# A change to a kernel

A Trainium2 kernel in raw Bass. Each change is traced through the code before it is run; then its result is given, and at the end why.

## The inputs

The reference program's inputs, by name, type and shape:

~~~text
x: float32 [2048, 128]
adj: float32 [2048, 2048]
L0_gnn_W: float32 [128, 128]
L0_gnn_bias: float32 [128]
L0_gnn_b: float32 [1]
L0_ffn_gate_w: float32 [128, 16]
L0_ffn_gate_b: float32 [16]
L0_ffn_w1: float32 [16, 128, 256]
L0_ffn_w2: float32 [16, 128, 256]
L0_ffn_w3: float32 [16, 256, 128]
L1_gnn_W1: float32 [64, 128]
L1_gnn_W2: float32 [64, 64]
L1_gnn_W3: float32 [64, 128]
L1_gnn_U1: float32 [2, 128, 128]
L1_gnn_U2: float32 [2, 128, 128]
L1_gnn_ln_g: float32 [128]
L1_gnn_ln_b: float32 [128]
L1_ffn_Wr: float32 [128, 8]
L1_ffn_br: float32 [8]
L1_ffn_W1: float32 [8, 128, 256]
L1_ffn_b1: float32 [8, 256]
L1_ffn_W2: float32 [8, 256, 128]
L1_ffn_b2: float32 [8, 128]
L1_ffn_gamma: float32 [128]
L1_ffn_beta: float32 [128]
~~~

## The kernel

This version passes the check below. Parts that the changes do not touch are left out, as marked.

~~~python
import math
from contextlib import ExitStack
import concourse.bass as bass
from concourse import mybir
ALU = mybir.AluOpType
ACT = mybir.ActivationFunctionType
F32 = mybir.dt.float32
BF16 = mybir.dt.bfloat16
I32 = mybir.dt.int32
U32 = mybir.dt.uint32
AX_X = mybir.AxisListType.X
P = 128
N = 2048
D = 128
NT = N // P
CH = 512
NC = N // CH
# ... lines 18 to 39 left out
def build(nc, x, adj, L0_gnn_W, L0_gnn_bias, L0_gnn_b, L0_ffn_gate_w, L0_ffn_gate_b, L0_ffn_w1,
# ... lines 41 to 43 left out
    with ExitStack() as ctx:
# ... lines 45 to 48 left out
        adjT = sb("adjT", [P, NT, N], BF16)
# ... lines 50 to 61 left out
        ones = sb("ones", [P, P])
        hacc = sb("hacc", [P, NT, D])
# ... lines 64 to 67 left out
        bank = ctx.enter_context(nc.psum_tensor("bank", [P, 8, CH], F32))
# ... lines 69 to 98 left out
        def transpose_in(pe, src, ready, value, done, banks=(4, 5, 6, 7)):
            if ready is not None:
                pe.wait_ge(ready, value)
            for c, b in enumerate(banks):
# ... lines 103 to 138 left out
        E, H = L0_ffn_w1.shape[0], L0_ffn_w1.shape[2]
# ... lines 140 to 154 left out
        parts = sb("parts", [P, 3, NT, D], BF16)
        room, at = parts[:, :, :, :].rearrange("p k t d -> p (k t d)").bitcast(F32), [0]
# ... lines 157 to 169 left out
        cum = part((NT + 1) * E).rearrange("p (t e) -> p t e", t=NT + 1)
# ... lines 171 to 186 left out
        tail = hacc[:, :, :].rearrange("p t d -> p (t d)")[:, 0:2 * W]
# ... lines 188 to 211 left out
        def pair_of(jp, c):
            return adjT[:, 2 * jp:2 * jp + 2, c * CH:(c + 1) * CH]
        def two(ap):
            return ap.rearrange("p (k n) -> p k n", k=2)
        with nc.Block() as block:
# ... lines 217 to 252 left out
            def _(pool):
# ... lines 254 to 266 left out
                nc.gpsimd.memset(ones[:, :], 1.0).then_inc(consts, 1)
# ... lines 268 to 276 left out
                nc.gpsimd.affine_select(out=upper, in_=ones[:, :], compare_op=ALU.is_gt, fill=0.0, base=0,
                                        pattern=[[1, P]], channel_multiplier=-1).then_inc(b_upper, 1)
                nc.gpsimd.memset(cum[:, 0, :], 0.0).then_inc(b_upper, 1)
# ... lines 280 to 303 left out
            def _(dve):
# ... lines 305 to 320 left out
                def add(c, p):
# ... lines 322 to 328 left out
                    elif p > 1:
# ... lines 330 to 360 left out
                def gate(c):
# ... lines 362 to 382 left out
                    for t in range(ts.start, ts.stop):
                        w = nc.vector.tensor_tensor(cum[:, t + 1, :], cum[:, t, :], ohs[:, t, :], ALU.add)
# ... lines 385 to 478 left out
                ch.link(nc.vector.tensor_tensor_scan(tab[:, LAST_, :], ones[:, 0:E], tab[:, BLOCKS, :], 0.0, ALU.mult,
# ... lines 480 to 523 left out
            def _(act):
# ... lines 525 to 541 left out
                def exp_of(c):
                    ts = slice(c * TPC, (c + 1) * TPC)
                    act.wait_ge(l21, c + 1)
                    nc.scalar.activation(gsm[:, 1, ts], gsm[:, 0, ts], ACT.Exp).then_inc(e21, 1)
# ... lines 546 to 557 left out
                for q in range(NQ):
# ... lines 559 to 567 left out
                    nc.scalar.activation(e2[:, q % EB, :], e1[:, q % 2, :], ACT.Exp, scale=8.0).then_inc(exp_done, 1)
# ... lines 569 to 595 left out
                def take_xT(m):
                    act.wait_ge(t_done, m + 1)
                    if m >= 2:
                        act.wait_ge(h_done, m - 1)
                    nc.scalar.activation(xsT[:, m % 2, :], bank[:, m % 2, 0:SB], ACT.Copy).then_inc(t_out, 1)
# ... lines 601 to 621 left out
                take_xT(0)
                for m in range(MB):
                    if m + 1 < MB:
                        take_xT(m + 1)
# ... lines 626 to 636 left out
            def _(pe):
# ... lines 638 to 656 left out
                def score(q):
# ... lines 658 to 662 left out
                    for k in range(2):
                        jt = 2 * p + k
                        mm = nc.tensor.matmul(bank[:, 2 * (q % 2) + k, :], xnT[:, jt * P:(jt + 1) * P],
                                              xnT[:, c * CH:(c + 1) * CH], start=True, stop=True)
                    mm.then_inc(s_done, 1)
                def gather(q):
# ... lines 669 to 676 left out
                    for k in range(2):
                        jt = 2 * p + k
                        mm = nc.tensor.matmul(bank[:, 4 + c % 2, :], xn[:, jt, :], pm[:, q % 4, k * CH:(k + 1) * CH],
                                              start=(jt == 0), stop=(jt == NT - 1))
                    mm.then_inc(pm_used, 1)
                def finish(c):
# ... lines 683 to 685 left out
                    for t in range(TPC):
                        for k in range(2):
                            mm = nc.tensor.matmul(bank[:, 7, t:t + 1], acc[:, k * CH + t * P:k * CH + (t + 1) * P],
                                                  ones[:, 0:1], start=(k == 0), stop=(k == 1))
# ... lines 690 to 710 left out
                def rank(c):
# ... lines 712 to 718 left out
                    mm = nc.tensor.matmul(bank[:, 7, P:P + TPC * E], ones[:, :], flat(cum, c * TPC, (c + 1) * TPC),
                                          start=False, stop=True)
                    if last:
                        mm = nc.tensor.matmul(bank[:, 7, P + TPC * E:P + (TPC + 1) * E], ones[:, :], cum[:, NT, :],
# ... lines 723 to 733 left out
                for q in range(NQ):
# ... lines 735 to 737 left out
                    if q == 5:
                        pe.wait_ge(ld_g, 32)
                        pe.wait_ge(consts, 2)
                        nc.tensor.matmul(bank[:, 7, 0:E], ones[:, :], gatew, start=True, stop=True).then_inc(csum_done, 1)
# ... lines 742 to 763 left out
                for c in range(NC):
                    for jt in range(NT):
                        mm = nc.tensor.matmul(bank[0:1, c, :], onesb[:, 0:1], adjT[:, jt, c * CH:(c + 1) * CH],
                                              start=(jt == 0), stop=(jt == NT - 1))
                    mm.then_inc(rsum_done, 1)
                for t in range(NT):
                    pe.wait_ge(rsum_out, t // TPC + 1)
                    mm = nc.tensor.matmul(bank[:, 4, t:t + 1], kk[0:1, t * P:(t + 1) * P], ones[0:1, 0:1],
# ... lines 772 to 818 left out
        G = 2
        NG = NT // G
        GW = G * P
        NSEG = (8, 16)
        ROUNDS = (4, 5)
# ... lines 824 to 841 left out
        low = hacc[:, :, :].rearrange("p t d -> p (t d)")
# ... lines 843 to 853 left out
        cum = sb("cum", [P, G, 8 * max(ROUNDS)])
# ... lines 855 to 877 left out
        (c_ld, c_ldg, c_wt, c_wt_out, c_xn, c_xT, c_xT_v, c_xT_a, c_kk, c_kk_v, c_kk_a, c_qq, c_qq_v, c_qq_a, c_id,
# ... lines 879 to 881 left out
        (l_done, nm_ready, p_ready, m_ready, f_ready, flags_up, flags_sum, tq_done, mt_out, pv_done, rx_done, rx_added,
         xa_out, ab_done, ab_rest, ab_part, ab_mid, ab_fin, w_done, sp_done, sp_part, tried, found, u_done, u_act, u_dve,
         add_done) = names(
            "c", "l_done", "nm_ready", "p_ready", "m_ready", "f_ready", "flags_up", "flags_sum", "tq_done", "mt_out",
            "pv_done", "rx_done", "rx_added", "xa_out", "ab_done", "ab_rest", "ab_part", "ab_mid",
            "ab_fin", "w_done", "sp_done", "sp_part",
            "tried", "found", "u_done", "u_act", "u_dve", "add_done")
        KB = ((4, 5, 6, 7), (0, 1, 2, 3))
        QB = ((0, 1, 2, 3), (0, 4, 5, 6))
# ... lines 891 to 897 stand in the diff
            b = 4 + 2 * (q % 2)
            return bank[:, b:b + 2, :].rearrange("p b (t k d) -> p (b t) k d", t=2, k=STEPS)
# ... lines 900 to 906 left out
        b2all = hacc[:, 0:ED, :]
        gam, bet, dbr = hacc[:, ED, :], hacc[:, ED + 1, :], hacc[:, ED + 2, :]
        b1all = hacc[:, ED + 3, 0:ED * HCD].rearrange("p (e c) -> p e c", e=ED)
        wr, brb = hacc[:, ED + 4, 0:ED], hacc[:, ED + 4, ED:2 * ED]
        r8 = hacc[:, ED + 5, 0:80].rearrange("p (k e) -> p k e", k=10)
        meanb = hacc[:, ED + 6, :]
# ... lines 913 to 933 left out
        with nc.Block() as block:
# ... lines 935 to 965 left out
            def _(pool):
# ... lines 967 to 969 left out
                nc.gpsimd.affine_select(out=negb[:, :], in_=negb[:, :], compare_op=ALU.not_equal, fill=-1.0, base=0,
                                        pattern=[[-1, P]], channel_multiplier=1).then_inc(c_id, 1)
# ... lines 972 to 975 left out
                for t in range(NT):
                    d = adjT[:, t, t * P:(t + 1) * P]
                    nc.gpsimd.tensor_tensor(d, d, identb[:, :], ALU.add).then_inc(c_id, 1)
# ... lines 979 to 981 left out
                    return bt[:, k, s:s + 1]
                def BI(k, s):
# ... lines 984 to 990 stand in the diff
                    nc.gpsimd.tensor_tensor(B(B_B, s), B(B_Y, s), B(B_R1, s), ALU.subtract)
                    nc.gpsimd.tensor_scalar(B(B_TG, s), BI(B_TG, s), 1.0 / SLOPE, None, ALU.mult)
                    pool.drain()
                    nc.gpsimd.tensor_scalar(B(B_U, s), BI(B_B, s), -1.0 / SLOPE, ONE + FIRST * OCTAVE, ALU.mult, ALU.add)
                    pool.drain()
                    nc.gpsimd.tensor_tensor(B(B_U, s), B(B_U, s), B(B_TG, s), ALU.add)
                    pool.drain()
                    nc.gpsimd.tensor_scalar(B(B_V, s), B(B_U, s), ONE, ONE - 9.5 * OCTAVE, ALU.min, ALU.max)
# ... lines 999 to 1005 stand in the diff
                    nc.gpsimd.tensor_tensor(B(B_Y, s), B(B_C, s), B(B_T2, s), ALU.mult)
                    nc.gpsimd.tensor_scalar(B(B_C, s), B(B_C, s), -1.0, N + 0.5, ALU.mult, ALU.add)
                    pool.drain()
                    nc.gpsimd.tensor_tensor(B(B_B, s), B(B_Y, s), B(B_R2, s), ALU.subtract)
                    nc.gpsimd.tensor_scalar(BI(B_C, s), BI(B_C, s), -1.0, 2.0 * ONE, ALU.mult, ALU.add)
                    pool.drain()
                    nc.gpsimd.tensor_scalar(B(B_U, s), BI(B_B, s), -1.0 / SLOPE, None, ALU.mult)
                    nc.gpsimd.tensor_scalar(B(B_C, s), B(B_C, s), REACH * OCTAVE, None, ALU.mult)
                    pool.drain()
                    nc.gpsimd.tensor_tensor(B(B_TG, s), B(B_TG, s), B(B_C, s), ALU.add)
                    pool.drain()
                    nc.gpsimd.tensor_tensor(B(B_U, s), B(B_U, s), B(B_TG, s), ALU.add)
                    pool.drain()
# ... lines 1019 to 1024 stand in the diff
                        after_second(g, s)
            @block.vector
            def _(dve):
# ... lines 1028 to 1039 left out
                def take_xT(n, c):
                    dve.wait_ge(c_xT, n * NC + c + 1)
                    nc.vector.tensor_copy(chunk_of(xnT, c), bank[:, c, :]).then_inc(c_xT_v, 1)
                def take_kk(n, c):
                    dve.wait_ge(c_kk, n * NC + c + 1)
                    nc.vector.tensor_copy(chunk_of(kk, c), bank[:, KB[n][c], :]).then_inc(c_kk_v, 1)
                def take_qq(n, c):
                    dve.wait_ge(c_qq, n * NC + c + 1)
                    nc.vector.tensor_copy(chunk_of(qq, c), bank[:, QB[n][c], :]).then_inc(c_qq_v, 1)
                take_xT(0, 0)
                take_xT(0, 2)
# ... lines 1051 to 1060 stand in the diff
                    dve.wait_ge(ab_part, 2 * q + 2)
                    nc.vector.tensor_tensor(rows4(r1s[:, q % 2, :]), ab_of(q)[:, :, 1, :], parts[:, 0, q * TPC:(q + 1) * TPC, :],
# ... lines 1063 to 1126 left out
                def add_pv(g):
# ... lines 1128 to 1130 left out
                    if not PV_FIRST[g]:
                        dve.wait_ge(rx_added, G * (g + 1))
                    for s in range(G):
                        nc.vector.scalar_tensor_tensor(
                            out=h[:, g * G + s, :], in0=bank[:, 7, s * P:(s + 1) * P],
# ... lines 1136 to 1142 stand in the diff
                        t = g * G + s
# ... lines 1144 to 1155 stand in the diff
                    dve.wait_ge(add_done, G * (g + 1))
                    dve.wait_ge(rx_added, G * (g + 1))
                    for s in range(G):
                        op(nc.vector.bn_stats(stats[:, g * G + s, :], h[:, g * G + s, :]))
                def group(n, g):
# ... lines 1161 to 1168 left out
                        dve.wait_ge(tq_done, gg * 4 * G)
                    if n and g == 1:
# ... lines 1171 to 1177 stand in the diff
                                out=lowg, in0=prob[:, b, s, :], scalar=bt[:, B_TB + b, s:s + 1], in1=prob[:, b, s, :],
                                op0=ALU.is_le, op1=ALU.mult, accum_out=S1(Q_, s)))
                            since(v)
                            for j in range(NSEG[n]):
                                vc = op(nc.vector.max(cg[:, s, 8 * j:8 * j + 8], lowg[:, j * SEG:(j + 1) * SEG]))
# ... lines 1183 to 1189 stand in the diff
                        op(nc.vector.tensor_scalar(S(FH), Z[:, b, :], -TOP_P, None, ALU.mult))
                    fh = ch.n
# ... lines 1192 to 1204 left out
                    for s in range(G):
                        since(got[s])
                        v = op(nc.vector.tensor_tensor_scan(cum[:, s, 0:R8], ones[:, 0:R8], top[:, s, 0:R8],
                                                            S1(FH, s), ALU.mult, ALU.add))
                    since(v)
                    v = op(nc.vector.tensor_tensor(cum[:, :, 0:R8], cum[:, :, 0:R8], top[:, :, 0:R8], ALU.is_ge))
                    since(v)
                    TV = tv[:, :, 0:R8]
                    v = op(nc.vector.scalar_tensor_tensor(out=TV, in0=cum[:, :, 0:R8], scalar=4.0, in1=top[:, :, 0:R8],
                                                          op0=ALU.mult, op1=ALU.add))
                    since(v)
                    vV = op(nc.vector.tensor_reduce(S(V_), TV, AX_X, ALU.min))
                    if n == 0 and g + 1 < NG:
# ... lines 1218 to 1225 stand in the diff
                    if n:
                        for s in range(G):
                            v = op(nc.vector.scalar_tensor_tensor(
                                out=tv[:, s, 0:R8], in0=top[:, s, 0:R8], scalar=S1(V_, s), in1=cum[:, s, 0:R8],
# ... lines 1230 to 1241 left out
                        for s in range(G):
                            since(e[s])
                            op(nc.vector.match_replace(mk[:, s, :N // 2 - 1:-1], eq8[:, 1, s, :],
                                                       prob[:, b, s, :N // 2 - 1:-1], 0.0))
                            since(f[s])
# ... lines 1247 to 1254 stand in the diff
                    for s in range(G):
                        if n:
# ... lines 1257 to 1264 left out
                    since(v)
                    nc.vector.scalar_tensor_tensor(out=fl[:, G:2 * G], in0=Z[:, b, :], scalar=TOP_P * (1 + SLACK),
# ... lines 1267 to 1274 stand in the diff
                            if RXG[k] == g:
                                add_rx(k)
# ... lines 1277 to 1285 left out
                    v = op(nc.vector.scalar_tensor_tensor(out=S(EM), in0=Z[:, b, :], scalar=1e-12, in1=S(SM),
                                                          op0=ALU.mult, op1=ALU.max))
# ... lines 1288 to 1293 stand in the diff
                rest(1)
                row_max(0, 1, 0)
# ... lines 1296 to 1307 left out
                for c in range(1, NC):
                    take_qq(n, c)
# ... lines 1310 to 1313 left out
                def xa_quad(p):
                    dve.wait_ge(u_done, 2 * p + 1)
# ... lines 1316 to 1329 stand in the diff
                    if g >= 2:
                        stats_of(g - 2)
# ... lines 1332 to 1363 left out
                nc.vector.tensor_scalar(meanb, ones[:, :], one[15], 1.0 / N, ALU.mult, ALU.mult).then_inc(d_meanb, 1)
# ... lines 1365 to 1423 left out
                    ch.link(nc.vector.tensor_tensor(y[:, ts, :], y[:, ts, :], bcast(gam.unsqueeze(1), b3), ALU.mult))
                    nc.vector.tensor_tensor(res[:, ts, :], res[:, ts, :], y[:, ts, :], ALU.add).then_inc(d_out, 1)
# ... lines 1426 to 1431 stand in the diff
                act.wait_ge(c_wt, 2)
                nc.scalar.activation(raw2[0:DA, DA:2 * DA], bank[0:DA, 5, 0:DA], ACT.Copy).then_inc(c_wt_out, 1)
# ... lines 1434 to 1439 left out
                def take_xT(n, c):
                    act.wait_ge(c_xT, n * NC + c + 1)
                    nc.scalar.activation(chunk_of(xnT, c), bank[:, c, :], ACT.Copy).then_inc(c_xT_a, 1)
                def take_kk(n, c):
                    act.wait_ge(c_kk, n * NC + c + 1)
                    nc.scalar.activation(chunk_of(kk, c), bank[:, KB[n][c], :], ACT.Copy).then_inc(c_kk_a, 1)
                def take_qq(n, c):
                    act.wait_ge(c_qq, n * NC + c + 1)
                    nc.scalar.activation(chunk_of(qq, c), bank[:, QB[n][c], :], ACT.Copy).then_inc(c_qq_a, 1)
# ... lines 1449 to 1456 stand in the diff
                    act.wait_ge(nm_ready, gg * G + s + 1)
                    if gg >= 2:
                        act.wait_ge(f_ready, gg - 1)
                    if n == 0:
                        nc.scalar.activation(cand[:, b, s, :], cand[:, b, s, :], ACT.Exp, bias=negm[:, b, s:s + 1])
                    nc.scalar.activation(prob[:, b, s, :], bank[:, 0:4, :].rearrange("p b n -> p (b n)"), ACT.Exp,
                                         bias=negm[:, b, s:s + 1], accum_out=Z[:, b, s:s + 1]).then_inc(p_ready, 1)
                def below(g, s, k):
# ... lines 1465 to 1475 stand in the diff
                                         accum_out=bt[:, 2 * k + B_R1, s:s + 1])
                    nc.scalar.activation(waste[:, s, 1, :], prob[:, b, s, :], ACT.Sign, bias=t, scale=-1.0,
                                         accum_out=bt[:, 2 * k + B_S1, s:s + 1]).then_inc(tried, 1)
                def copy_MT(n, g, k):
                    gg = n * NG + g
                    s, q = divmod(k, 4)
                    act.wait_ge(tq_done, gg * 4 * G + k + 1)
                    if k == 0 and gg:
                        act.wait_ge(pv_done, G * gg)
                    nc.scalar.activation(MT[:, 4 * q:4 * q + 4, s * P:(s + 1) * P],
                                         bank[:, 5 + q % 2, :].rearrange("p (j i) -> p j i", j=4),
                                         ACT.Copy).then_inc(mt_out, 1)
                def take_ab(q):
                    act.wait_ge(ab_done, q + 1)
                    nc.scalar.activation(hacc[:, q * TPC:(q + 1) * TPC, :], ab_of(q)[:, :, 0, :], ACT.Copy
                                         ).then_inc(ab_part, 1)
                    nc.scalar.activation(parts[:, 0, q * TPC:(q + 1) * TPC, :], ab_of(q)[:, :, 1, :], ACT.Copy
                                         ).then_inc(ab_part, 1)
                def second(q):
                    act.wait_ge(ab_rest, q + 1)
                    nc.scalar.activation(parts[:, 1, q * TPC:(q + 1) * TPC, :].rearrange("p t d -> p (t d)"),
# ... lines 1497 to 1503 stand in the diff
                        nc.scalar.activation(parts[:, j, q * TPC:(q + 1) * TPC, :].rearrange("p t d -> p (t d)"),
                                             bank[:, WB[half][i], :], ACT.Copy).then_inc(sp_part, 1)
                def take_pv(g):
                    act.wait_ge(pv_done, G * (g + 1))
                    act.wait_ge(f_ready, g + 1)
# ... lines 1509 to 1516 stand in the diff
                take_ab(2)
                second(1)
# ... lines 1519 to 1527 stand in the diff
                        second(3)
                    if g + 1 < NG:
# ... lines 1530 to 1541 stand in the diff
                nc.scalar.activation(kk[:, N - GW:N], bank[:, LAST[1], 0:GW], ACT.Copy).then_inc(c_kk_a, 1)
                def take_u(p):
# ... lines 1544 to 1547 left out
                exp(1, 0, 0)
                for p in range(2):
                    take_u(p)
                act.wait_ge(c_id, NT + 1)
                below(0, 0, 0)
# ... lines 1553 to 1581 stand in the diff
                                         accum_out=sums4[:, i:i + 1]).then_inc(d_xT_out, 1)
                act.wait_ge(d_nm, 1)
                nc.scalar.activation(r8[:, EX8, :], r8[:, LG, :], ACT.Exp, bias=one[0], accum_out=one[1]
                                     ).then_inc(d_ex, 1)
                act.wait_ge(d_nm, 2)
                nc.scalar.activation(r8[:, EX8, :], r8[:, RW, :], ACT.Exp, bias=one[3], accum_out=one[4]
                                     ).then_inc(d_ex, 1)
                act.wait_ge(d_top, 1)
                nc.scalar.activation(one[7], one[6], ACT.Exp).then_inc(d_e21, 1)
# ... lines 1591 to 1600 left out
            def _(pe):
# ... lines 1602 to 1617 left out
                def make_kk(n, c):
                    nc.tensor.matmul(bank[:, KB[n][c], :], wkk[:, :], chunk_of(xnT, c), start=True, stop=True
                                     ).then_inc(c_kk, 1)
                def make_qq(n, c):
                    nc.tensor.matmul(bank[:, QB[n][c], :], wqq[:, :], chunk_of(xnT, c), start=True, stop=True
                                     ).then_inc(c_qq, 1)
                def logits(n, g, s, ready=None):
                    T = (n * NG + g) * G + s
                    if T:
                        pe.wait_ge(p_ready, T)
                    for c in range(NC):
                        if ready:
                            ready(c)
                        lo = 64 * (c % 2)
# ... lines 1632 to 1658 stand in the diff
                        pe.wait_ge(ab_rest, q - 1)
                    b = 4 + 2 * (q % 2)
                    for i in range(TPC):
                        o = (i % 2) * STEPS * D
                        mm = nc.tensor.matmul(bank[:, b + i // 2, o:o + STEPS * D], tile_of(xnT, q * TPC + i),
                                              UT[:, 0:STEPS, :].rearrange("p k d -> p (k d)"), start=True, stop=True)
# ... lines 1665 to 1671 stand in the diff
                            pe.wait_ge(sp_part, 6)
                        else:
                            pe.wait_ge(c_id, NT + 1)
                    for i in range(2):
                        q = 2 * half + i
                        if j:
                            pe.wait_ge(sp_part, 6 * half + 2 * (j - 1) + i + 1)
                        mm = nc.tensor.matmul(bank[:, WB[half][i], :], ident[:, :],
                                              hacc[:, q * TPC:(q + 1) * TPC, :].rearrange("p t d -> p (t d)"), start=True,
                                              stop=(j == 0))
                        for k in range(j):
                            mm = nc.tensor.matmul(bank[:, WB[half][i], :], negb[:, :],
                                                  parts[:, k, q * TPC:(q + 1) * TPC, :].rearrange("p t d -> p (t d)"),
                                                  start=False, stop=(k == j - 1))
                        mm.then_inc(sp_done, 1)
                def turn_mk(n, g, ks):
                    gg = n * NG + g
                    for k in ks:
                        s, q = divmod(k, 4)
                        if k == 0:
                            pe.wait_ge(m_ready, gg + 1)
                        if gg or k >= 2:
                            pe.wait_ge(mt_out, gg * 4 * G + k - 1)
                        for j in range(4):
                            jt = 4 * q + j
                            mm = nc.tensor.transpose(bank[:, 5 + q % 2, j * P:(j + 1) * P],
                                                     mk[:, s, jt * P:(jt + 1) * P], ident[:, :])
                        mm.then_inc(tq_done, 1)
                def pv(n, g, s):
                    gg = n * NG + g
                    pe.wait_ge(mt_out, gg * 4 * G + 4 * (s + 1))
                    if s == 0:
                        if n == 0 and g:
                            pe.wait_ge(xa_out, G * g)
                        if n and g == 0:
                            pe.wait_ge(sp_part, 12)
                        if n and g:
                            pe.wait_ge(add_done, G * g)
                    src = xa2 if n else h
                    for jt in range(NT):
                        mm = nc.tensor.matmul(bank[:, 7, s * P:(s + 1) * P], MT[:, jt, s * P:(s + 1) * P],
                                              src[:, jt, :], start=(jt == 0), stop=(jt == NT - 1))
                    mm.then_inc(pv_done, 1)
                def flag_sum(gg):
                    pe.wait_ge(flags_up, 2 * (gg + 1))
                    pe.wait_ge(mt_out, gg * 4 * G)
                    if gg == NG:
                        pe.wait_ge(u_act, NC)
                    nc.tensor.matmul(bank[0:1, 5, 0:2 * G], ones[:, 0:1], fl[:, :], start=True, stop=True
                                     ).then_inc(flags_sum, 1)
                for c in range(NC):
                    turn_x(0, c)
                pe.wait_ge(c_wt_out, 4)
# ... lines 1725 to 1748 stand in the diff
                        pe.wait_ge(p_ready, NG * G)
                        for c in range(3):
                            pe.wait_ge(xa_out, (c + 1) * TPC)
                            turn_x(1, c)
                    if g:
# ... lines 1754 to 1782 stand in the diff
                    pe.wait_ge(c_kk_a, 2 + c + 1)
                    if c == 3:
                        pe.wait_ge(c_kk_v, 2 + 1)
                def u_quad(p):
                    for k in range(2):
                        j = 2 * p + k
                        if j < 3:
                            pe.wait_ge(c_qq_v, 2 + 1 + j)
                        elif k:
                            pe.wait_ge(u_dve, (j - 3) // 2 + 1)
                        else:
                            pe.wait_ge(u_act, (j - 3) // 2 + 1)
                        for i in range(TPC):
                            mm = nc.tensor.matmul(bank[:, UB[j % 3], i * P:(i + 1) * P], tile_of(xnT, p * TPC + i),
# ... lines 1797 to 1845 stand in the diff
                    for t in range(a, e):
                        pe.wait_ge(d_xn, t + 1)
# ... lines 1848 to 1889 left out
~~~

## The check

Each version is built for the chip and then run in the instruction-level simulator with its race detector on. The run must end, and the outputs must be finite and agree with the reference within bounds. A version can fail by a data race, a semaphore race, a deadlock, NaN or inf, wrong values, a read of memory that it has not written, or a refusal by the build. The simulator fills memory that was never written with NaN and refuses most reads of bytes that still belong to an earlier tile.

## Change 1, to the kernel above

~~~diff
--- before.py
+++ after.py
@@ -891,7 +891,8 @@
         LAST = (3, 7)
         UB = (7, 5, 6)
         WB = ((6, 4), (4, 7))
-        RB = (4, 7)
+        WT = [(0, 1, 2)] + [(2 + g,) for g in range(1, NG)] + [(10, 11), (12, 13), (14, 15)]
+        WU = [4] * NG + [4, 7, 4]
         RXG = (2, 2, 3, 3, 4, 4, 5, 5)
         PV_FIRST = [k + 1 < RXG[k] + k % 2 for k in range(NG)]
         def ab_of(q):
@@ -984,7 +985,7 @@
                     return bt[:, k, s:s + 1].bitcast(I32)
                 def after_first(g, s):
                     b = g % 2
-                    pool.wait_ge(tried, 4 * g + s + 1)
+                    pool.wait_ge(tried, 4 * g + (s if g else 2 * s) + 1)
                     nc.gpsimd.tensor_scalar(B(B_Y, s), B(B_S1, s), float(N), 0.5 * 2.0 ** FIRST, ALU.add, ALU.mult)
                     nc.gpsimd.tensor_scalar(B(B_TG, s), Z[:, b, s:s + 1], 1.0 - TOP_P, None, ALU.mult)
                     pool.drain()
@@ -999,7 +1000,7 @@
                     nc.gpsimd.tensor_scalar(BI(B_T2, s), B(B_U, s), ONE, ONE - 9.5 * OCTAVE, ALU.min, ALU.max
                                             ).then_inc(found, 1)
                 def after_second(g, s):
-                    pool.wait_ge(tried, 4 * g + 2 + s + 1)
+                    pool.wait_ge(tried, 4 * g + (s + 3 if g else 2 * s + 2))
                     nc.gpsimd.tensor_scalar(B(B_C, s), B(B_S2, s), float(N), 0.5, ALU.add, ALU.mult)
                     nc.gpsimd.tensor_tensor(B(B_TG, s), B(B_TG, s), B(B_V, s), ALU.add)
                     pool.drain()
@@ -1019,6 +1020,11 @@
                     nc.gpsimd.tensor_scalar(BI(B_TB + g % 2, s), B(B_U, s), ONE + OCTAVE, ONE - 9.5 * OCTAVE, ALU.min, ALU.max
                                             ).then_inc(found, 1)
                 for g in range(NG):
+                    if g == 0:
+                        for s in range(G):
+                            after_first(g, s)
+                            after_second(g, s)
+                        continue
                     for s in range(G):
                         after_first(g, s)
                     for s in range(G):
@@ -1051,10 +1057,9 @@
                 for v in (ch.n,):
                     since(v)
                 op(nc.vector.reciprocal(rinv[:, :], rinv[:, :]))
+                take_qq(0, 0)
                 take_kk(0, 1)
-                take_qq(0, 0)
                 take_kk(0, 3)
-                take_qq(0, 2)
                 def flat_parts(j, q):
                     return parts[:, j, q * TPC:(q + 1) * TPC, :].rearrange("p t d -> p (t d)")
                 def rest(q):
@@ -1136,7 +1141,7 @@
                             scalar=fsc[:, g % 2, s:s + 1], in1=h[:, g * G + s, :], op0=ALU.mult, op1=ALU.add
                             ).then_inc(add_done, 1)
                 def add_rx(g):
-                    dve.wait_ge(rx_done, NG + g + 1)
+                    dve.wait_ge(rx_done, len(WT) + g + 1)
                     if PV_FIRST[g]:
                         dve.wait_ge(add_done, G * (g + 1))
                     for s in range(G):
@@ -1144,12 +1149,11 @@
                         nc.vector.scalar_tensor_tensor(out=h[:, t, :], in0=bank[:, 4, s * P:(s + 1) * P],
                                                        scalar=rinv[:, t:t + 1], in1=h[:, t, :], op0=ALU.mult,
                                                        op1=ALU.add).then_inc(rx_added, 1)
-                def take_w(g):
-                    dve.wait_ge(rx_done, g + 1)
+                def take_w(u):
+                    dve.wait_ge(rx_done, u + 1)
                     dve.wait_ge(ab_part, 2 * NC)
-                    for s in range(G):
-                        t = g * G + s
-                        nc.vector.scalar_tensor_tensor(out=hacc[:, t, :], in0=bank[:, RB[g % 2], s * P:(s + 1) * P],
+                    for i, t in enumerate(WT[u]):
+                        nc.vector.scalar_tensor_tensor(out=hacc[:, t, :], in0=bank[:, WU[u], i * P:(i + 1) * P],
                                                        scalar=rinv[:, t:t + 1], in1=hacc[:, t, :],
                                                        op0=ALU.mult, op1=ALU.add).then_inc(w_done, 1)
                 def stats_of(g):
@@ -1171,7 +1175,7 @@
                         dve.wait_ge(sp_done, 12)
                     if n:
                         for s in range(G):
-                            dve.wait_ge(found, 4 * g + 2 + s + 1)
+                            dve.wait_ge(found, 4 * g + (s + 3 if g else 2 * s + 2))
                             if s:
                                 since(vc)
                             v = op(nc.vector.scalar_tensor_tensor(
@@ -1183,7 +1187,7 @@
                             if s == 0 and g + 1 < NG:
                                 row_max(n, g + 1, 1)
                             if g == 0:
-                                take_w(3 + s)
+                                take_w(NG + 1 + s)
                         op(nc.vector.scalar_tensor_tensor(out=S(FH), in0=Z[:, b, :], scalar=1.0 - TOP_P, in1=S(Q_),
                                                           op0=ALU.mult, op1=ALU.subtract))
                     else:
@@ -1218,8 +1222,6 @@
                         row_max(n, g + 1, 1)
                     since(vV)
                     dve.wait_ge(tq_done, gg * 4 * G)
-                    if n and g == 0:
-                        take_w(5)
                     for k in range(0, NG, 2):
                         if n and RXG[k] == g:
                             add_rx(k)
@@ -1247,8 +1249,6 @@
                             e[s] = op(nc.vector.match_replace(mk[:, s, N // 2 - 1::-1], eq8[:, 0, s, :],
                                                               prob[:, b, s, N // 2 - 1::-1], 0.0))
                         src = mk
-                        if g == 0:
-                            take_w(6)
                     else:
                         src = prob[:, b, :, :]
                         e = [0] * G
@@ -1267,8 +1267,10 @@
                                                    in1=S(F_), op0=ALU.mult, op1=ALU.is_le).then_inc(flags_up, 1)
                     if g + 2 < NG:
                         row_max(n, g + 2, 0)
-                    if n and g == 0:
-                        take_w(7)
+                    if n == 0:
+                        if g == 0:
+                            dve.wait_ge(c_id, NT + 1)
+                        take_w(g)
                     if n and g:
                         add_pv(g - 1)
                         for k in range(1, NG, 2):
@@ -1288,6 +1290,7 @@
                     since(v)
                     nc.vector.reciprocal(fsc[:, b, :], S(EM)).then_inc(f_ready, 1)
                 row_max(0, 0, 0)
+                take_qq(0, 2)
                 rest(0)
                 row_max(0, 0, 1)
                 third(0)
@@ -1316,14 +1319,11 @@
                     nc.vector.tensor_tensor(quad(h, p), quad(h, p), psum_quad(UB[2 * p % 3]), ALU.add).then_inc(u_dve, 1)
                 for p in range(2):
                     xa_quad(p)
-                dve.wait_ge(c_id, NT + 1)
-                take_w(0)
                 row_max(n, 0, 1)
                 for p in range(2, NC):
                     xa_quad(p)
-                take_w(1)
                 row_max(n, 1, 0)
-                take_w(2)
+                take_w(NG)
                 dve.wait_ge(u_dve, NC)
                 for g in range(NG):
                     group(n, g)
@@ -1426,6 +1426,7 @@
                 dve.wait_ge(d_out, NC)
             @block.scalar
             def _(act):
+                nc.scalar.activation(cum[:, 0, 0:1], ones[:, 0:1], ACT.Exp)
                 act.wait_ge(c_wt, 1)
                 nc.scalar.activation(wkk[:, :].rearrange("p (r k) -> p r k", r=2),
                                      bcast(bank[:, 4, 0:DA].unsqueeze(1), [P, 2, DA]), ACT.Copy).then_inc(c_wt_out, 1)
@@ -1449,8 +1450,8 @@
                 take_xT(0, 1)
                 take_xT(0, 3)
                 take_kk(0, 0)
+                take_kk(0, 2)
                 take_qq(0, 1)
-                take_kk(0, 2)
                 take_qq(0, 3)
                 def exp(n, g, s):
                     b, gg = g % 2, n * NG + g
@@ -1465,11 +1466,11 @@
                     b, gg = g % 2, NG + g
                     act.wait_ge(p_ready, gg * G + s + 1)
                     if k:
-                        act.wait_ge(found, 4 * g + s + 1)
+                        act.wait_ge(found, 4 * g + (s if g else 2 * s) + 1)
                         t = bt[:, B_T2, s:s + 1]
                     else:
                         if g:
-                            act.wait_ge(found, 4 * (g - 1) + 2 + s + 1)
+                            act.wait_ge(found, 4 * (g - 1) + (s + 3 if g > 1 else 2 * s + 2))
                         t = first[:, 0:1]
                     waste = waste1 if g else waste0
                     nc.scalar.activation(waste[:, s, 0, :], prob[:, b, s, :], ACT.Relu, bias=t, scale=-1.0,
@@ -1497,7 +1498,7 @@
                                          r1s[:, q % 2, :], ACT.Copy).then_inc(ab_mid, 1)
                 def take_part(half, j):
                     if half == 0 and j == 0:
-                        act.wait_ge(rx_done, NG)
+                        act.wait_ge(rx_done, len(WT))
                     for i in range(2):
                         q = 2 * half + i
                         act.wait_ge(sp_done, 6 * half + 2 * j + i + 1)
@@ -1509,8 +1510,8 @@
                     for s in range(G):
                         nc.scalar.activation(xa2[:, g * G + s, :], bank[:, 7, s * P:(s + 1) * P], ACT.Copy,
                                              scale=fsc[:, g % 2, s:s + 1]).then_inc(xa_out, 1)
+                exp(0, 0, 0)
                 take_ab(0)
-                exp(0, 0, 0)
                 take_ab(1)
                 second(0)
                 exp(0, 0, 1)
@@ -1519,9 +1520,16 @@
                 for g in range(NG + 1):
                     if g + 1 < NG:
                         exp(0, g + 1, 0)
+                    if g == NG:
+                        for c in range(3):
+                            take_xT(1, c)
                     if g:
                         for k in range(4 * G):
                             copy_MT(0, g - 1, k)
+                            if g == NG and k in (1, 3, 5):
+                                take_kk(1, k // 2)
+                    if g == NG:
+                        take_qq(1, 0)
                     if g == 0:
                         take_ab(3)
                         second(2)
@@ -1530,12 +1538,6 @@
                         exp(0, g + 1, 1)
                     if g:
                         take_pv(g - 1)
-                    if g == NG - 1:
-                        for c in range(3):
-                            take_xT(1, c)
-                        for c in range(3):
-                            take_kk(1, c)
-                        take_qq(1, 0)
                 act.wait_ge(c_xT, NC + NC + 1)
                 nc.scalar.activation(xnT[:, N - GW:N], bank[:, LAST[1], 0:GW], ACT.Copy).then_inc(c_xT_a, 1)
                 act.wait_ge(c_kk, NC + NC + 1)
@@ -1553,29 +1555,32 @@
                 exp(1, 0, 1)
                 for p in range(2, NC):
                     take_u(p)
+                below(0, 0, 1)
                 below(0, 1, 0)
-                below(0, 0, 1)
+                exp(1, 1, 0)
                 below(0, 1, 1)
-                for g in range(NG + 1):
+                below(1, 0, 0)
+                exp(1, 1, 1)
+                take_part(0, 0)
+                below(1, 1, 0)
+                take_part(0, 1)
+                take_part(0, 2)
+                below(1, 0, 1)
+                take_part(1, 0)
+                below(1, 1, 1)
+                take_part(1, 1)
+                take_part(1, 2)
+                for g in range(1, NG + 1):
                     if g + 1 < NG:
                         exp(1, g + 1, 0)
-                    if g == 1:
-                        take_part(1, 0)
-                    if g:
-                        for k in range(4 * G):
-                            copy_MT(1, g - 1, k)
-                            if g == 1 and k == 1:
-                                take_part(1, 1)
-                                take_part(1, 2)
+                    for k in range(4 * G):
+                        copy_MT(1, g - 1, k)
                     if g + 1 < NG:
                         below(g + 1, 0, 0)
                         exp(1, g + 1, 1)
                         below(g + 1, 1, 0)
                         below(g + 1, 0, 1)
                         below(g + 1, 1, 1)
-                    if g == 0:
-                        for j in range(3):
-                            take_part(0, j)
                 for i, (a, e) in enumerate(XS):
                     act.wait_ge(d_xT, i + 1)
                     nc.scalar.activation(xnT[:, a * P:e * P], bank[:, XB[i], 0:(e - a) * P], ACT.Copy,
@@ -1632,27 +1637,36 @@
                         nc.tensor.matmul(bank[:, c, :], qq[lo:lo + DA, (g * G + s) * P:(g * G + s + 1) * P],
                                          kk[lo:lo + DA, c * CH:(c + 1) * CH], start=True, stop=True
                                          ).then_inc(l_done, 1)
-                def rx(w, g):
-                    if w == 0 and g == 0:
+                def rx_tile(b, i, t):
+                    for jt in range(NT):
+                        for k in range(3):
+                            mm = nc.tensor.matmul(bank[:, b, i * P:(i + 1) * P], adjT[:, jt, t * P:(t + 1) * P],
+                                                  parts[:, k, jt, :], start=(jt == 0 and k == 0),
+                                                  stop=(jt == NT - 1 and k == 2))
+                    return mm
+                def rx_first(u):
+                    if u == 0:
                         pe.wait_ge(c_id, NT + 1)
                         pe.wait_ge(ab_fin, NC)
+                    elif u < NG:
+                        pe.wait_ge(w_done, WT[u][0])
+                    elif u == NG:
+                        pe.wait_ge(w_done, WT[u][0])
                         pe.wait_ge(c_qq_v, 2 + 1)
-                    if w and g == 0:
+                    elif u == NG + 1:
+                        pe.wait_ge(u_dve, NC)
+                    else:
+                        pe.wait_ge(w_done, WT[u - 1][0])
+                    for i, t in enumerate(WT[u]):
+                        mm = rx_tile(WU[u], i, t)
+                    mm.then_inc(rx_done, 1)
+                def rx(g):
+                    if g:
+                        pe.wait_ge(rx_added, G * g)
+                    else:
                         pe.wait_ge(sp_part, 12)
-                    if w == 0 and g == 1:
-                        pe.wait_ge(u_dve, NC)
-                    if w and g:
-                        pe.wait_ge(rx_added, G * g)
-                    if w == 0 and g >= 2:
-                        pe.wait_ge(w_done, G * (g - 1))
-                    b = 4 if w else RB[g % 2]
                     for s in range(G):
-                        t = g * G + s
-                        for jt in range(NT):
-                            for k in range(3):
-                                mm = nc.tensor.matmul(bank[:, b, s * P:(s + 1) * P], adjT[:, jt, t * P:(t + 1) * P],
-                                                      parts[:, k, jt, :], start=(jt == 0 and k == 0),
-                                                      stop=(jt == NT - 1 and k == 2))
+                        mm = rx_tile(4, s, g * G + s)
                     mm.then_inc(rx_done, 1)
                 def make_ab(q):
                     if q >= 2:
@@ -1665,7 +1679,7 @@
                     mm.then_inc(ab_done, 1)
                 def less_w(half, j):
                     if j == 0:
-                        pe.wait_ge(w_done, NT if half else NT - G)
+                        pe.wait_ge(w_done, NT)
                         pe.wait_ge(u_act, NC)
                         pe.wait_ge(u_dve, NC)
                         if half:
@@ -1725,24 +1739,31 @@
                 for c in range(NC):
                     pe.wait_ge(c_xT_a if c % 2 else c_xT_v, c // 2 + 1)
                     make_kk(0, c)
-                    make_qq(0, c)
+                    if c == 0:
+                        make_qq(0, c)
                 def ready0(c):
                     if c == 0:
                         pe.wait_ge(c_qq_v, 1)
                     pe.wait_ge(c_kk_v if c % 2 else c_kk_a, c // 2 + 1)
-                    pe.wait_ge(c_qq_a if c % 2 else c_qq_v, c // 2 + 1)
                 logits(0, 0, 0, ready0)
+                for c in range(1, NC):
+                    make_qq(0, c)
+                pe.wait_ge(c_qq_a, 2)
+                pe.wait_ge(c_qq_v, 2)
                 make_ab(0)
                 make_ab(1)
                 logits(0, 0, 1)
                 make_ab(2)
                 logits(0, 1, 0)
                 make_ab(3)
-                for g in range(NG + 1):
+                for g in range(NG):
                     if g:
                         turn_mk(0, g - 1, range(2))
+                        rx_first(g)
                     if g + 1 < NG:
                         logits(0, g + 1, 1)
+                    if g == 0:
+                        rx_first(0)
                     if g:
                         turn_mk(0, g - 1, range(2, 8))
                     if g == NG - 1:
@@ -1754,29 +1775,30 @@
                         pv(0, g - 1, 0)
                     if g + 2 < NG:
                         logits(0, g + 2, 0)
-                    if g < NG:
-                        flag_sum(g)
+                    flag_sum(g)
                     if g:
                         pv(0, g - 1, 1)
-                    if g == NG - 1:
-                        for c in range(3):
-                            pe.wait_ge(c_xT_a, 2 + c + 1)
-                            make_kk(1, c)
-                        pe.wait_ge(c_kk_a, 2 + 1)
-                        make_qq(1, 0)
+                turn_mk(0, NG - 1, range(2))
+                for c in range(3):
+                    pe.wait_ge(c_xT_a, 2 + c + 1)
+                    make_kk(1, c)
+                    turn_mk(0, NG - 1, range(2 * c + 2, 2 * c + 4))
+                pe.wait_ge(c_kk_a, 2 + 1)
+                make_qq(1, 0)
+                for s in range(G):
+                    pv(0, NG - 1, s)
                 pe.wait_ge(xa_out, NT)
                 for i, b in enumerate(LAST):
                     for k in range(2):
                         t = NT - 4 + 2 * i + k
                         mm = nc.tensor.transpose(bank[:, b, k * P:(k + 1) * P], xa2[:, t, :], ident[:, :])
                     mm.then_inc(c_xT, 1)
+                make_qq(1, 1)
                 for i, b in enumerate(LAST):
                     pe.wait_ge(c_xT_a if i else c_xT_v, 2 + (4 if i else 1))
                     o = N - CH + i * GW
                     nc.tensor.matmul(bank[:, b, 0:GW], wkk[:, :], xnT[:, o:o + GW], start=True, stop=True
                                      ).then_inc(c_kk, 1)
-                for c in range(1, NC):
-                    make_qq(1, c)
                 def ready1(c):
                     if c == 0:
                         pe.wait_ge(c_qq_a, 2 + 1)
@@ -1797,49 +1819,41 @@
                                                   UT[:, STEPS + k, :], start=True, stop=True)
                         mm.then_inc(u_done, 1)
                 logits(1, 0, 0, ready1)
+                for c in range(2, NC):
+                    make_qq(1, c)
                 for p in range(2):
                     u_quad(p)
-                rx(0, 0)
                 logits(1, 0, 1)
                 for p in range(2, NC):
                     u_quad(p)
-                rx(0, 1)
                 logits(1, 1, 0)
-                rx(0, 2)
-                for g in range(NG + 1):
-                    if g:
-                        turn_mk(1, g - 1, range(2))
-                    if g == 1:
-                        less_w(1, 1)
+                rx_first(NG)
+                rx_first(NG + 1)
+                logits(1, 1, 1)
+                rx_first(NG + 2)
+                for j in range(3):
+                    less_w(0, j)
+                logits(1, 2, 0)
+                for j in range(3):
+                    less_w(1, j)
+                flag_sum(NG)
+                for g in range(1, NG + 1):
+                    turn_mk(1, g - 1, range(2))
                     if g + 1 < NG:
                         logits(1, g + 1, 1)
-                    if g == 1:
-                        less_w(1, 2)
-                    if g:
-                        turn_mk(1, g - 1, range(2, 8))
-                        for k in range(0, NG, 2):
-                            if RXG[k] == g:
-                                rx(1, k)
-                        pv(1, g - 1, 0)
-                    if g == 0:
-                        for k in range(3, 6):
-                            rx(0, k)
+                    turn_mk(1, g - 1, range(2, 8))
+                    for k in range(0, NG, 2):
+                        if RXG[k] == g:
+                            rx(k)
+                    pv(1, g - 1, 0)
                     if g + 2 < NG:
                         logits(1, g + 2, 0)
-                    if g == 0:
-                        for k in range(6, NG):
-                            rx(0, k)
-                        for j in range(3):
-                            less_w(0, j)
-                    if g:
-                        pv(1, g - 1, 1)
+                    pv(1, g - 1, 1)
                     for k in range(1, NG, 2):
                         if RXG[k] == g:
-                            rx(1, k)
+                            rx(k)
                     if g < NG:
                         flag_sum(NG + g)
-                    if g == 0:
-                        less_w(1, 0)
                 for i, (a, e) in enumerate(XS):
                     if i == len(XS) - 1:
                         pe.wait_ge(add_done, NT)
~~~

### Trace

1. The diff in order.
 - Constants: `RB` goes; `WT`/`WU` name tiles and banks (4, 7) for the first pass over `rx`.
 - Pool: `tried` thresholds for g == 0; order becomes first/second per s.
 - DVE start: `take_qq(0, 0)` before `take_kk(0, 1)`; `take_qq(0, 2)` moves behind `row_max(0, 0, 0)`.
 - DVE: `add_rx` threshold `len(WT) + g + 1`; `take_w(u)` walks `WT[u]`; `found` thresholds; the `take_w` calls move, most into phase 0 groups.
 - ACT: a first Exp of `ones` into `cum[:, 0, 0:1]`; `take_kk(0, 2)` before `take_qq(0, 1)`; `exp(0, 0, 0)` before `take_ab(0)`; the phase 1 handover, `below` and `take_part` reordered.
 - PE: `rx` split into `rx_tile`, `rx_first`, `rx`; `less_w` waits `NT`; `make_qq(0, 1..3)` moves behind `logits(0, 0, 0)`; `make_qq(1, 1)` before the last kk pieces and `make_qq(1, 2..3)` behind `logits(1, 0, 0)`; loops reordered.

2. `WT`. NG = 8. u = 0 is tiles 0,1,2; u = 1..7 are 3..9; u = 8,9,10 are (10,11), (12,13), (14,15). That is 16 tiles, 11 units. `WU` has 8 + 3 = 11 entries. `rx_first(1)` waits `w_done` 3, the middle u = 4 waits 6, u = 8 waits 10, u = 10 waits `WT[9][0]` = 12. Each equals the tiles already drained from bank 4. `less_w` then waits 16, which `take_w` supplies. The counts agree.

3. `rx_done` for the second use: `add_rx(0)` waits 11 + 0 + 1 = 12, the first `rx` being increment 12. `take_part(0, 0)` waits 11. The old constants NG = 8 matched 8 units; these match 11.

4. `tried` and `found` at g = 0. ACT order is `below(0, 0, 0)`, `(0, 0, 1)`, `(0, 1, 0)`, `(0, 1, 1)`, with increments 1 to 4. Pool waits 1, 2, 3, 4 for first/second of s = 0, then of s = 1. `below(0, s, 1)` waits `found` 2s + 1, that is 1 and 3. `below(1, 0, 0)` waits 2, the second of s = 0; `below(1, 1, 0)` waits 4. At g = 2 the formula gives 4 + 3 = 7 for s = 0, and the non-zero groups keep the old order. Closed.

5. The new ACT instruction reads `ones[:, 0:1]` and writes fp32 `cum[:, 0, 0:1]`. Who writes `ones`? `nc.gpsimd.memset(ones[:, :], 1.0)` in the earlier Block, under the same name. The second Block stands after it in the same function. The DVE scan overwrites that `cum` element after `p_ready`, which comes from a later ACT instruction. The Trainium skill describes the ScalarE queue as strict FIFO. Operands are SBUF and legal. Nothing fails here on the printed lines.

6. Start of PE in phase 0. For c = 0: wait `c_xT_v` 1, `make_kk(0, 0)` to bank 4, `make_qq(0, 0)` to bank 0. For c = 1..3 only kk, to banks 5, 6, 7. `ready0(0)` waits `c_qq_v` 1, so bank 0 has been read by DVE. `ready0(c)` waits on kk copies: ACT copies chunks 0 and 2, DVE 1 and 3. `logits(0, 0, 0)` uses columns 0..127 of qq, inside chunk 0. Its inputs are covered, and it writes `bank[:, c, :]` for c = 0..3: all four logits chunks of row tile 0 lie in banks 0 to 3.

7. Which banks do the moved `make_qq(0, 1..3)` write? `make_qq` writes `bank[:, QB[n][c], :]`, and `QB = ((0, 1, 2, 3), (0, 4, 5, 6))` stands unchanged. So c = 1, 2, 3 write banks 1, 2, 3, all 512 columns, `start=True`. These are the banks that hold the logits of step 6.

8. Does a wait stand between? The added lines are
 `logits(0, 0, 0, ready0)`
 `for c in range(1, NC): make_qq(0, c)`
 and only afterwards `pe.wait_ge(c_qq_a, 2)` and `pe.wait_ge(c_qq_v, 2)`. `make_qq` itself has no wait. The guard for reuse of the logits banks here is `if T: pe.wait_ge(p_ready, T)` inside `logits`, at the next tile; it comes too late for these three writes. Before the change all of `make_qq` ran before the logits, so the question did not arise.

9. Who reads the logits? DVE issues `row_max(0, 0, 0)` before `take_qq(0, 2)`; its body is left out, but it has to yield the `negm`/`nm_ready` that exp waits for, from the logits. ACT's `exp(0, 0, 0)` reads `bank[:, 0:4, :]` after `nm_ready` 1. PE moves on to bank 1 as soon as the fourth logits matmul has been issued, while DVE's read of banks 0..3 can only start from `l_done`. Nothing orders PE's writes of banks 1..3 with the DVE read. DVE does not wait on `c_qq` 2..4 before it either: its last such wait is `c_qq` 1 for `take_qq(0, 0)`. Per the Trainium skill's PSUM page, a TensorE write and a VectorE read of one bank and quadrant at once is a collision.

10. Could the ACT side rescue it? ACT runs `take_qq(0, 1)` and `take_qq(0, 3)` first, which wait `c_qq` 2 and 4, then `exp(0, 0, 0)`. That orders exp behind the overwrites, so exp would read qq numbers in banks 1 to 3 in place of logits. The values of tile 0 would be wrong as well, finite or not.

11. Does anything stop earlier? `row_max` needs only `l_done`, which the four logits matmuls give; `take_qq(0, 2)` follows; ACT's copies need `c_qq` 2 and 4, already issued by PE. `c_qq_a` 2 and `c_qq_v` 2 are reached. No deadlock precedes the overlap.

12. Phase 1, briefly. `make_qq(1, 2..3)` write `QB[1]` = banks 5, 6, outside the logits banks 0 to 3, so moving them behind `logits(1, 0, 0)` does not repeat the fault. `make_qq(1, 1)` writes bank 4 after `xa_out` NT; bank 4 was drained by `take_w(7)` before that; its exact ordering is minor beside step 9.

13. Weighing: the overwrite of banks 1..3 against `row_max(0, 0, 0)` is unordered on every schedule and comes at the very start of the block. Wrong values follow from the same place, but the race detector meets the unordered pair first. The forecast is a data race on PSUM.

Verdict before the run: it fails with a data race (chance of passing: 3 in 100).

### Result

The version failed with a data race.

~~~text
PsumBankConflict: PSUM bank conflict (core 0): DVE READ(bank) and the earlier PE WRITE(bank) both use PSUM bank 1, partitions 0-31, and nothing orders them: the earlier instruction is PE instruction #914 and engine DVE is only synchronized with PE instructions through #911.
Prior Instruction I-9818 :  PE Matmult out=[dt.float32@bank_set+512:[[4096, 128], [1, 512]]] in=[dt.float32@xnT_set+512:[[2048, 128], [1, 512]], dt.float32@wqq_set:[[128, 128], [1, 128]]] start_tensor_calc=True stop_tensor_calc=True tile_size=(128, 128) tile_position=(0, 0)  update:S[c_qq]++1
Current Instruction I-5602 : DVE Max wait:S[c_l_done]>=2 out=[dt.float32@cand_set+16:[[256, 128], [1, 8]]] in=[dt.float32@bank_set+512:[[4096, 128], [1, 256]]]  update:S[c_ch_v]++1
~~~

## Trying a fix

Steps 7 to 9 found it: PE #914 is `make_qq(0, 1)` at `bank_set+512`, and the DVE Max, waiting `c_l_done` 2, knows PE only through #911. A repair must keep the moved qq off banks 1-3; banks 5-7 are free after `ready0`.

~~~diff
--- before.py
+++ after.py
@@ -888,5 +888,5 @@
             "tried", "found", "u_done", "u_act", "u_dve", "add_done")
         KB = ((4, 5, 6, 7), (0, 1, 2, 3))
-        QB = ((0, 1, 2, 3), (0, 4, 5, 6))
+        QB = ((0, 5, 6, 7), (0, 4, 5, 6))
         LAST = (3, 7)
         UB = (7, 5, 6)
~~~

`ready0` reaches `c_kk_v` 2 and `c_kk_a` 2 before the last logits matmul, so banks 5, 6, 7 have been copied out before qq lands there. Both copy engines take their bank from `QB`, and `c_qq_a` 2 with `c_qq_v` 2 guard `make_ab`. The counts stay. The risk is a second fault in the reordered later work, such as `ab_fin` or the `waste` buffers, whose lines are partly left out. Chance of passing: 84 in 100.

The patched version passed the check.

The run confirms that qq chunks 1 to 3 in banks 5, 6 and 7 meet no unordered access, and that `make_ab` and the reordered later work, which the forecast doubted over partly left-out lines, pass the check; the patched version was not run on a chip. The patch cures the fault: it adds no wait and keeps the later `make_qq(0, 1..3)`. It gives up no part of the change. The try says that a repair must keep the moved qq off banks 1 to 3, which is too strict: PE could wait for `p_ready` 1 before `make_qq(0, 1)`, if ACT's `take_qq(0, 1)` and `take_qq(0, 3)` also moved behind `exp(0, 0, 0)`. Without that move the wait would deadlock, since ACT waits for `c_qq` 2 before that exp (neither was run).

## Why change 1 failed

A PSUM bank and quadrant that one engine reads may be rewritten by another engine only after its last reader. Before the change, `ready0` waited for each qq copy ahead of that chunk's logits. The Trainium skill's PSUM page makes a TensorE write and a VectorE read in one bank and quadrant at once a hardware error with wrong data. A chip is harmed even without overlap in time, since ACT takes `c_qq` 2 and 4 before `exp(0, 0, 0)` reads the overwritten banks (not run).

The trace in hindsight. Steps 7 to 9 decided it, and they hold. The message settles that the DVE read waits on `l_done` and touches bank 1, which step 9 inferred because the body of `row_max` is left out. Step 10's second fault, exp reading qq numbers, follows from the ACT order in the code but was not run; the patched version lacks it, since banks 1 to 3 are no longer overwritten. Step 12's ordering of `make_qq(1, 1)` was left loosely argued, and step 5's order of the later scan rests partly on left-out lines; the patched version keeps both and passed the check.

To carry over. When a matmul is moved behind another stage that writes PSUM, look up its output banks again in the bank table, and look for a wait between that stage's readers and the moved write.
